# A change to a kernel

A Trainium2 kernel in Tile for eight cores. Each change is traced through the code before it is run; then its result is given, and at the end why.

## The inputs

From the reference program:

~~~python
kernel_name = 'mk_seq_preln_d1_jaxref_r8_98e748'
_drawn_inputs = setup_float32
def setup_float32(seed: int=0):
    np.random.seed(seed)
    _w = jnp.asarray
    def _L0_attn_setup():
        import jax, jax.numpy as jnp
        import numpy as np
        FEATS = 128
        HEAD = 16
        HEAD_DIM = FEATS // HEAD
        EPS = 1e-12
        def _l2norm(t):
            n = jnp.sqrt(jnp.sum(t * t, axis=-1, keepdims=True))
            return t / jnp.maximum(n, EPS)
        key = jax.random.key(0)
        ks = jax.random.split(key, 10)
        s = 0.02
        inp = {'x': jax.random.normal(ks[0], (4, 256, FEATS), dtype=jnp.float32), 'Wq': jax.random.normal(ks[1], (FEATS, FEATS), dtype=jnp.float32) * s, 'bq': jnp.zeros((FEATS,), dtype=jnp.float32), 'Wk': jax.random.normal(ks[2], (FEATS, FEATS), dtype=jnp.float32) * s, 'bk': jnp.zeros((FEATS,), dtype=jnp.float32), 'Wv': jax.random.normal(ks[3], (FEATS, FEATS), dtype=jnp.float32) * s, 'bv': jnp.zeros((FEATS,), dtype=jnp.float32), 'Wo': jax.random.normal(ks[4], (FEATS, FEATS), dtype=jnp.float32) * s, 'bo': jnp.zeros((FEATS,), dtype=jnp.float32), 'm': jnp.full((HEAD,), 0.5, dtype=jnp.float32)}
        return inp
    _L0_attn_in = _L0_attn_setup()
    def _L0_ffn_setup():
        import jax, jax.numpy as jnp
        import numpy as np
        B, S, H, E, K = (4, 256, 128, 8, 2)
        F = 4 * H
        key = jax.random.key(0)
        ks = jax.random.split(key, 6)
        s_h = 1.0 / np.sqrt(H)
        s_f = 1.0 / np.sqrt(F)
        return {'x': jax.random.normal(ks[0], (B, S, H), dtype=jnp.float32), 'Wg': jax.random.uniform(ks[1], (E, H), minval=-s_h, maxval=s_h, dtype=jnp.float32), 'w1': jax.random.uniform(ks[2], (E, H, F), minval=-s_h, maxval=s_h, dtype=jnp.float32), 'b1': jax.random.uniform(ks[3], (E, F), minval=-s_h, maxval=s_h, dtype=jnp.float32), 'w2': jax.random.uniform(ks[4], (E, F, H), minval=-s_f, maxval=s_f, dtype=jnp.float32), 'b2': jax.random.uniform(ks[5], (E, H), minval=-s_f, maxval=s_f, dtype=jnp.float32)}
    _L0_ffn_in = _L0_ffn_setup()
    _d = {'L0_attn_x': _L0_attn_in['x'], 'L0_attn_Wq': _L0_attn_in['Wq'], 'L0_attn_bq': _L0_attn_in['bq'], 'L0_attn_Wk': _L0_attn_in['Wk'], 'L0_attn_bk': _L0_attn_in['bk'], 'L0_attn_Wv': _L0_attn_in['Wv'], 'L0_attn_bv': _L0_attn_in['bv'], 'L0_attn_Wo': _L0_attn_in['Wo'], 'L0_attn_bo': _L0_attn_in['bo'], 'L0_attn_m': _L0_attn_in['m'], 'L0_ffn_Wg': _L0_ffn_in['Wg'], 'L0_ffn_w1': _L0_ffn_in['w1'], 'L0_ffn_b1': _L0_ffn_in['b1'], 'L0_ffn_w2': _L0_ffn_in['w2'], 'L0_ffn_b2': _L0_ffn_in['b2']}
    _x0 = _d['L0_attn_x']
    _d['L0_attn_x'] = jax.random.normal(jax.random.fold_in(jax.random.key(0), 1), (16, 256, 128), dtype=_x0.dtype)
    del _x0
    return _d
def setup_float32(seed=0):
    import zlib
    import numpy as np
    out = dict(_drawn_inputs(seed))
    spreads = {'L0_attn_bq': (0.0, 0.597),
     'L0_attn_bk': (0.0, 0.298),
     'L0_attn_bv': (0.0, 0.297),
     'L0_attn_bo': (0.0, 0.1),
     'L0_attn_m': (0.5, 0.6)}
    factors = {'L0_attn_Wk': 3.393, 'L0_attn_Wv': 3.557, 'L0_ffn_b1': 8.0, 'L0_ffn_b2': 6.768}
    for name, (base, spread) in spreads.items():
        noise = np.random.default_rng([zlib.crc32(name.encode()), seed]).standard_normal(out[name].shape)
        drawn = base * np.exp(spread * noise) if base else spread * noise
        out[name] = jnp.asarray(drawn.astype(out[name].dtype))
    for name, factor in factors.items():
        out[name] = (out[name] * factor).astype(out[name].dtype)
    return out
def setup_inputs():
    return {k: jnp.asarray(v).astype(jnp.bfloat16) for k, v in setup_float32(0).items()}
~~~

## The kernel

This version passes the check below.

~~~python
import math
import concourse.bass as bass
import concourse.tile as tile
from concourse import mybir
from concourse.kernels.custom_comms.mesh import tile_mesh_allgather_device
F32 = mybir.dt.float32
BF = mybir.dt.bfloat16
ALU = mybir.AluOpType
ACTF = mybir.ActivationFunctionType
AX = mybir.AxisListType
def input_shard_spec():
    return {"L0_attn_x": (("core_a", "core_b", "hbm"), None, None)}
def kernel(tc: tile.TileContext, ins: dict, outs: list) -> None:
    nc = tc.nc
    ins = {k: v[:] for k, v in ins.items()}
    out = outs[0][:]
    x = ins["L0_attn_x"]
    E, C, NT = 8, 4, 4
    ctx = []
    def pool(name, **kw):
        p = tc.tile_pool(name=name, **kw)
        ctx.append(p)
        return p.__enter__()
    cst = pool("cst", bufs=1)
    wk = pool("wk", bufs=1)
    gp = pool("gp", bufs=6)
    xt = cst.tile([128, 2, 2, 128], BF, name="xt")
    nc.sync.dma_start(out=xt[:], in_=x.rearrange("b (p j) f -> p b j f", j=2))
    wqkv = cst.tile([128, 3, 128], BF, name="wqkv")
    nc.scalar.dma_start(out=wqkv[:, 0, :], in_=ins["L0_attn_Wq"])
    nc.scalar.dma_start(out=wqkv[:, 1, :], in_=ins["L0_attn_Wk"])
    nc.scalar.dma_start(out=wqkv[:, 2, :], in_=ins["L0_attn_Wv"])
    wo = cst.tile([128, 128], BF, name="wo")
    brow = cst.tile([1, 4, 128], BF, name="brow")
    for i, n in enumerate(["bq", "bk", "bv", "bo"]):
        nc.sync.dma_start(out=brow[:, i, :], in_=ins["L0_attn_" + n].unsqueeze(0))
    mcol = cst.tile([16, 1], BF, name="mcol")
    nc.sync.dma_start(out=mcol[:], in_=ins["L0_attn_m"].unsqueeze(1))
    wg = cst.tile([8, 128], BF, name="wg")
    b1r = cst.tile([8, 512], BF, name="b1r")
    b2r = cst.tile([8, 128], BF, name="b2r")
    w1 = cst.tile([128, 8, 512], BF, name="w1")
    w2 = cst.tile([128, 8, 4, 128], BF, name="w2")
    nc.sync.dma_start(out=wo[:], in_=ins["L0_attn_Wo"])
    nc.sync.dma_start(out=wg[:], in_=ins["L0_ffn_Wg"])
    nc.sync.dma_start(out=b1r[:], in_=ins["L0_ffn_b1"])
    nc.sync.dma_start(out=b2r[:], in_=ins["L0_ffn_b2"])
    w1v = ins["L0_ffn_w1"].rearrange("e h f -> h e f")
    w2v = ins["L0_ffn_w2"].rearrange("e (p c) h -> p e c h", c=4)
    for g in range(4):
        nc.sync.dma_start(out=w1[:, 2 * g : 2 * g + 2, :], in_=w1v[:, 2 * g : 2 * g + 2, :])
        nc.sync.dma_start(out=w2[:, 2 * g : 2 * g + 2], in_=w2v[:, 2 * g : 2 * g + 2])
    ident = cst.tile([128, 128], BF, name="ident")
    nc.vector.memset(ident[:], 1.0)
    nc.gpsimd.affine_select(out=ident[:], in_=ident[:], pattern=[[1, 128]], compare_op=ALU.is_equal,
                            fill=0.0, base=0, channel_multiplier=-1)
    eh = cst.tile([16, 128], BF, name="eh")
    nc.vector.memset(eh[:], 1.0)
    nc.gpsimd.affine_select(out=eh[:], in_=eh[:], pattern=[[1, 128]], compare_op=ALU.is_ge,
                            fill=0.0, base=0, channel_multiplier=-8)
    nc.gpsimd.affine_select(out=eh[:], in_=eh[:], pattern=[[-1, 128]], compare_op=ALU.is_ge,
                            fill=0.0, base=7, channel_multiplier=8)
    ones = cst.tile([1, 512], BF, name="ones")
    nc.vector.memset(ones[:], 1.0)
    ps = pool("ps", bufs=1, space=bass.MemoryType.PSUM)
    th = wk.tile([16, 1], F32, name="th")
    cpw = wk.tile([16, 2], F32, name="cpw")
    nc.vector.memset(cpw[:, 0:1], 1.0 / math.e)
    nc.vector.memset(cpw[:, 1:2], 1.0 / 256.0)
    sh = wk.tile([16, 1], F32, name="sh")
    nc.gpsimd.tensor_tensor(th[:], cpw[:, 0:1], mcol[:], ALU.pow)
    nc.vector.tensor_scalar(th[:], th[:], 1.0, None, ALU.add)
    nc.vector.reciprocal(th[:], th[:])
    nc.gpsimd.tensor_tensor(sh[:], cpw[:, 1:2], th[:], ALU.pow)
    esc = wk.tile([16, 128], F32, name="esc")
    nc.vector.tensor_scalar(esc[:], eh[:], sh[:], None, ALU.mult)
    eh32 = wk.tile([16, 128], F32, name="eh32")
    nc.vector.tensor_copy(eh32[:], eh[:])
    p_m = ps.tile([128, 512], F32, name="p_m", tag="misc", bufs=2)
    nc.tensor.matmul(p_m[:, 0:128], esc[:], eh32[:], start=True, stop=True)
    nc.tensor.matmul(p_m[:, 128:256], eh[:], eh[:], start=True, stop=True)
    smask = wk.tile([128, 128], F32, name="smask")
    nc.vector.tensor_copy(smask[:], p_m[:, 0:128])
    bones = wk.tile([128, 128], BF, name="bones")
    nc.vector.tensor_copy(bones[:], p_m[:, 128:256])
    p_w = ps.tile([128, 5, 8], BF, name="p_w", tag="misc", bufs=2)
    nc.tensor.transpose(p_w[:, 4, :], wg[:], ident[:8, :8])
    b1v = b1r[:].rearrange("e (p c) -> e p c", c=4)
    for c in range(C):
        nc.tensor.transpose(p_w[:, c, :], b1v[:, :, c], ident[:8, :8])
    b1t = cst.tile([128, 5, 8], F32, name="b1t")
    nc.vector.tensor_copy(b1t[:], p_w[:])
    wgt = cst.tile([128, 8], BF, name="wgt")
    nc.vector.tensor_copy(wgt[:], p_w[:, 4, :])
    mhalf = cst.tile([128, 4], F32, name="mhalf")
    nc.vector.memset(mhalf[:], -0.5)
    def layernorm(src, dst, nm):
        st = wk.tile([128, 4, 6], F32, name="st" + nm)
        mv = wk.tile([128, 4, 2], F32, name="mv" + nm)
        rs = wk.tile([128, 4], F32, name="rs" + nm)
        for t in range(NT):
            nc.vector.bn_stats(out=st[:, t, :], in_=src[t])
            nc.vector.bn_aggr(out=mv[:, t, :], in_=st[:, t, :])
        nc.vector.tensor_scalar(rs[:], mv[:, :, 1], 1e-5, None, ALU.add)
        nc.gpsimd.tensor_tensor(rs[:], rs[:], mhalf[:], ALU.pow)
        for t in range(NT):
            nc.vector.tensor_scalar(dst[t], src[t], mv[:, t, 0:1], rs[:, t : t + 1], ALU.subtract, ALU.mult)
    xs = [xt[:, t // 2, t % 2, :] for t in range(NT)]
    xh = wk.tile([128, 4, 128], BF, name="xh")
    layernorm(xs, [xh[:, t, :] for t in range(NT)], "1")
    p_t = ps.tile([128, 512], BF, name="p_t", tag="misc", bufs=2)
    for t in range(NT):
        nc.tensor.transpose(p_t[:, t * 128 : (t + 1) * 128], xh[:, t, :], ident[:])
    xT = wk.tile([128, 512], BF, name="xT")
    nc.scalar.copy(xT[:], p_t[:])
    p_q = ps.tile([128, 512], F32, name="p_q", tag="eo", bufs=2)
    nc.tensor.matmul(p_q[:], wqkv[:, 0, :], xT[:], start=True, stop=False)
    nc.tensor.matmul(p_q[:], brow[:, 0, :], ones[:], start=False, stop=True)
    p_kv = [ps.tile([128, 2, 256], F32, name=f"p_kv{i}", tag="h", bufs=4) for i in range(2)]
    for t in range(NT):
        o = p_kv[t // 2][:, t % 2, :]
        nc.tensor.matmul(o, xT[:, t * 128 : (t + 1) * 128], wqkv[:, 1:3, :], start=True, stop=False)
        nc.tensor.matmul(o, ones[:, 0:128], brow[:, 1:3, :], start=False, stop=True)
    sqk = wk.tile([128, 4, 128], F32, name="sqk")
    ssk = wk.tile([128, 4, 16], F32, name="ssk")
    kh = wk.tile([128, 4, 128], BF, name="kh")
    vv = wk.tile([128, 4, 128], BF, name="vv")
    for i in range(2):
        nc.scalar.activation(sqk[:, 2 * i : 2 * i + 2, :], p_kv[i][:, :, 0:128], ACTF.Square)
        nc.scalar.copy(vv[:, 2 * i : 2 * i + 2, :], p_kv[i][:, :, 128:256])
        nc.vector.tensor_reduce(ssk[:, 2 * i : 2 * i + 2, :],
                                sqk[:, 2 * i : 2 * i + 2, :].rearrange("p t (h d) -> p t h d", d=8), AX.X, ALU.add)
        nc.scalar.activation(ssk[:, 2 * i : 2 * i + 2, :], ssk[:, 2 * i : 2 * i + 2, :], ACTF.Sqrt)
        nc.vector.reciprocal(ssk[:, 2 * i : 2 * i + 2, :], ssk[:, 2 * i : 2 * i + 2, :])
        for j in range(2):
            nc.vector.scalar_tensor_tensor(
                kh[:, 2 * i + j, :].rearrange("p (h d) -> p h d", d=8),
                ssk[:, 2 * i + j, :].unsqueeze(2).to_broadcast([128, 16, 8]), 1e12,
                p_kv[i][:, j, 0:128].rearrange("p (h d) -> p h d", d=8), ALU.min, ALU.mult)
    sqq = wk.tile([128, 512], BF, name="sqq")
    nc.scalar.activation(sqq[:], p_q[:], ACTF.Square)
    p_s = ps.tile([128, 512], F32, name="p_s", tag="misc", bufs=2)
    nc.tensor.matmul(p_s[:], bones[:], sqq[:], start=True, stop=True)
    rq = wk.tile([128, 512], F32, name="rq")
    nc.scalar.activation(rq[:], p_s[:], ACTF.Sqrt)
    qh = wk.tile([128, 512], BF, name="qh")
    nc.vector.reciprocal(rq[:], rq[:])
    nc.vector.scalar_tensor_tensor(qh[:], rq[:], 1e12, p_q[:], ALU.min, ALU.mult)
    p_vk = ps.tile([128, 2, 128], F32, name="p_vk", tag="misc", bufs=2)
    vkm = wk.tile([128, 2, 128], BF, name="vkm")
    mb = wk.tile([128, 2, 128], BF, name="mb")
    p_mb = ps.tile([128, 2, 128], F32, name="p_mb", tag="misc", bufs=2)
    for b in range(2):
        for j in range(2):
            nc.tensor.matmul(p_vk[:, b, :], vv[:, 2 * b + j, :], kh[:, 2 * b + j, :], start=(j == 0), stop=(j == 1))
    nc.vector.tensor_tensor(vkm[:], p_vk[:], smask[:].unsqueeze(1).to_broadcast([128, 2, 128]), ALU.mult)
    for b in range(2):
        nc.tensor.matmul(p_mb[:, b, :], vkm[:, b, :], wo[:], start=True, stop=True)
    nc.vector.tensor_copy(mb[:], p_mb[:])
    p_y = ps.tile([128, 4, 128], F32, name="p_y", tag="eo", bufs=2)
    for t in range(NT):
        nc.tensor.matmul(p_y[:, t, :], qh[:, t * 128 : (t + 1) * 128], mb[:, t // 2, :], start=True, stop=False)
        nc.tensor.matmul(p_y[:, t, :], ones[:, 0:128], brow[:, 3, :], start=False, stop=True)
    x1 = wk.tile([128, 4, 128], F32, name="x1")
    nc.vector.tensor_tensor(x1[:], p_y[:], xt[:].rearrange("p b j f -> p (b j) f"), ALU.add)
    xh2 = wk.tile([128, 4, 128], BF, name="xh2")
    layernorm([x1[:, t, :] for t in range(NT)], [xh2[:, t, :] for t in range(NT)], "2")
    p_t2 = ps.tile([128, 512], BF, name="p_t2", tag="misc", bufs=2)
    for t in range(NT):
        nc.tensor.transpose(p_t2[:, t * 128 : (t + 1) * 128], xh2[:, t, :], ident[:])
    xT2 = wk.tile([128, 512], BF, name="xT2")
    nc.vector.tensor_copy(xT2[:], p_t2[:])
    p_g = ps.tile([128, 4, 8], F32, name="p_g", tag="misc", bufs=2)
    for t in range(NT):
        nc.tensor.matmul(p_g[:, t, :], xT2[:, t * 128 : (t + 1) * 128], wgt[:], start=True, stop=True)
    lg = wk.tile([128, 4, 8], F32, name="lg")
    nc.vector.tensor_copy(lg[:], p_g[:])
    mx = wk.tile([128, 4, 8], F32, name="mx")
    for t in range(NT):
        nc.vector.max(out=mx[:, t, :], in_=lg[:, t, :])
    msk = wk.tile([128, 4, 8], F32, name="msk")
    nc.vector.tensor_tensor(msk[:], lg[:], mx[:, :, 1:2].to_broadcast([128, 4, 8]), ALU.is_ge)
    nc.vector.tensor_tensor(lg[:], lg[:], mx[:, :, 0:1].to_broadcast([128, 4, 8]), ALU.subtract)
    ce = wk.tile([128, 4, 8], F32, name="ce")
    nc.vector.memset(ce[:], math.e)
    nc.gpsimd.tensor_tensor(lg[:], ce[:], lg[:], ALU.pow)
    sm = wk.tile([128, 4], F32, name="sm")
    nc.vector.tensor_reduce(sm[:], lg[:], AX.X, ALU.add)
    nc.vector.reciprocal(sm[:], sm[:])
    nc.vector.tensor_tensor(lg[:], lg[:], msk[:], ALU.mult)
    gate = wk.tile([128, 4, 8], F32, name="gate")
    nc.vector.tensor_tensor(gate[:], lg[:], sm[:].unsqueeze(2).to_broadcast([128, 4, 8]), ALU.mult)
    gbf = wk.tile([128, 4, 8], BF, name="gbf")
    nc.vector.tensor_copy(gbf[:], gate[:])
    p_gt = ps.tile([8, 512], BF, name="p_gt", tag="misc", bufs=2)
    for t in range(NT):
        nc.tensor.transpose(p_gt[:, t * 128 : (t + 1) * 128], gbf[:, t, :], ident[:])
    gT = wk.tile([8, 512], BF, name="gT")
    nc.vector.tensor_copy(gT[:], p_gt[:])
    p_b2 = ps.tile([128, 4, 128], F32, name="p_b2", tag="misc", bufs=2)
    for t in range(NT):
        nc.tensor.matmul(p_b2[:, t, :], gT[:, t * 128 : (t + 1) * 128], b2r[:], start=True, stop=True)
    acc = wk.tile([128, 4, 128], F32, name="acc")
    nc.vector.tensor_tensor(acc[:], p_b2[:], x1[:], ALU.add)
    mine = wk.tile([128, 4, 128], BF, name="mine")
    w1x = w1[:].rearrange("h e (p c) -> h e c p", c=4)
    for e in range(E):
        p_e = ps.tile([128, 4, 128], F32, name="p_e", tag="eo", bufs=2)
        gs = []
        for c in range(C):
            p_h = ps.tile([128, 512], F32, name="p_h", tag="h", bufs=4)
            nc.tensor.matmul(p_h[:], w1x[:, e, c, :], xT2[:], start=True, stop=True)
            g = gp.tile([128, 512], BF, name="g")
            nc.scalar.activation(g[:], p_h[:], ACTF.Gelu, bias=b1t[:, c, e : e + 1])
            gs.append(g)
        for t in range(NT):
            for c in range(C):
                nc.tensor.matmul(p_e[:, t, :], gs[c][:, t * 128 : (t + 1) * 128], w2[:, e, c, :],
                                 start=(c == 0), stop=(c == C - 1))
        for t in range(NT):
            dst = mine if e == E - 1 else acc
            nc.vector.scalar_tensor_tensor(dst[:, t, :], p_e[:, t, :], gate[:, t, e : e + 1], acc[:, t, :],
                                           ALU.mult, ALU.add)
    every = cst.tile([128, 8, 512], BF, name="every")
    tile_mesh_allgather_device(tc, every[:], mine[:].rearrange("p t f -> p (t f)"), "R p f -> S p R f",
                               replica_groups=[list(range(8))])
    ov = out.rearrange("(r b) (p j) f -> p r b j f", r=8, j=2)
    ev = every[:].rearrange("p r (b j f) -> p r b j f", b=2, j=2)
    for r in range(8):
        nc.sync.dma_start(out=ov[:, r], in_=ev[:, r])
    for p in reversed(ctx):
        p.__exit__(None, None, None)
~~~

## The check

Each version is built for the chip and then run in the instruction-level simulator with its race detector on. The run must end, and the outputs must be finite and agree with the reference within bounds. A version can fail by a data race, a semaphore race, a deadlock, NaN or inf, wrong values, a read of memory that it has not written, or a refusal by the build. The simulator fills memory that was never written with NaN and refuses most reads of bytes that still belong to an earlier tile. Tile gives a tile its slot at its first write; tiles of one tag take their slots in the order in which the code first writes them, while other ready work may be reordered; a deadlock over slots is found when the kernel is built. The race detector takes semaphore waits and drains, with what follows from them, as order. Queue order serves between TensorE's matmuls and transposes, except in the row-tile case below; on another engine it does not order a compute instruction's write after an earlier compute instruction's read, whatever the distance. It also counts as data races, when nothing orders them, two engines on one PSUM bank and 32-partition quadrant, reads included; two matmuls from different row tiles of one tiling mode into one bank and quadrant; and two Pool instructions in which different Q7 cores both read or both write the same 16 partitions, the cores being counted from each operand's start partition. A wait on an engine's compute instruction covers its earlier compute instructions. Most reads of SBUF or PSUM bytes last written under another tensor's name are refused, padding included.

## Change 1, to the kernel above

~~~diff
--- before.py
+++ after.py
@@ -1,13 +1,13 @@
-import math
 import concourse.bass as bass
 import concourse.tile as tile
 from concourse import mybir
-from concourse.kernels.custom_comms.mesh import tile_mesh_allgather_device
+from concourse.libnrt import PhysicalAddress, get_dma_mask_from_physical, logical_to_physical_core_id
 F32 = mybir.dt.float32
 BF = mybir.dt.bfloat16
 ALU = mybir.AluOpType
 ACTF = mybir.ActivationFunctionType
 AX = mybir.AxisListType
+ENG = mybir.EngineType
 def input_shard_spec():
     return {"L0_attn_x": (("core_a", "core_b", "hbm"), None, None)}
 def kernel(tc: tile.TileContext, ins: dict, outs: list) -> None:
@@ -15,41 +15,53 @@
     ins = {k: v[:] for k, v in ins.items()}
     out = outs[0][:]
     x = ins["L0_attn_x"]
-    E, C, NT = 8, 4, 4
+    E, C = 8, 4
     ctx = []
     def pool(name, **kw):
         p = tc.tile_pool(name=name, **kw)
         ctx.append(p)
         return p.__enter__()
     cst = pool("cst", bufs=1)
-    wk = pool("wk", bufs=1)
-    gp = pool("gp", bufs=6)
+    wk = pool("wk", bufs=2)
+    gp = pool("gp", bufs=3)
+    ps = pool("ps", bufs=2, space=bass.MemoryType.PSUM)
+    every = cst.tile([128, 2, 8, 256], BF, name="every")
+    ov = out.rearrange("(r b) (p j) f -> b p r (j f)", r=8, j=2)
     xt = cst.tile([128, 2, 2, 128], BF, name="xt")
-    nc.sync.dma_start(out=xt[:], in_=x.rearrange("b (p j) f -> p b j f", j=2))
     wqkv = cst.tile([128, 3, 128], BF, name="wqkv")
-    nc.scalar.dma_start(out=wqkv[:, 0, :], in_=ins["L0_attn_Wq"])
-    nc.scalar.dma_start(out=wqkv[:, 1, :], in_=ins["L0_attn_Wk"])
-    nc.scalar.dma_start(out=wqkv[:, 2, :], in_=ins["L0_attn_Wv"])
     wo = cst.tile([128, 128], BF, name="wo")
     brow = cst.tile([1, 4, 128], BF, name="brow")
-    for i, n in enumerate(["bq", "bk", "bv", "bo"]):
-        nc.sync.dma_start(out=brow[:, i, :], in_=ins["L0_attn_" + n].unsqueeze(0))
     mcol = cst.tile([16, 1], BF, name="mcol")
-    nc.sync.dma_start(out=mcol[:], in_=ins["L0_attn_m"].unsqueeze(1))
     wg = cst.tile([8, 128], BF, name="wg")
-    b1r = cst.tile([8, 512], BF, name="b1r")
     b2r = cst.tile([8, 128], BF, name="b2r")
     w1 = cst.tile([128, 8, 512], BF, name="w1")
+    w1c = cst.tile([128, 8, 512], BF, name="w1c")
+    w1p = cst.tile([128, 8, 512], BF, name="w1p")
     w2 = cst.tile([128, 8, 4, 128], BF, name="w2")
-    nc.sync.dma_start(out=wo[:], in_=ins["L0_attn_Wo"])
-    nc.sync.dma_start(out=wg[:], in_=ins["L0_ffn_Wg"])
-    nc.sync.dma_start(out=b1r[:], in_=ins["L0_ffn_b1"])
-    nc.sync.dma_start(out=b2r[:], in_=ins["L0_ffn_b2"])
     w1v = ins["L0_ffn_w1"].rearrange("e h f -> h e f")
     w2v = ins["L0_ffn_w2"].rearrange("e (p c) h -> p e c h", c=4)
-    for g in range(4):
-        nc.sync.dma_start(out=w1[:, 2 * g : 2 * g + 2, :], in_=w1v[:, 2 * g : 2 * g + 2, :])
-        nc.sync.dma_start(out=w2[:, 2 * g : 2 * g + 2], in_=w2v[:, 2 * g : 2 * g + 2])
+    nc.sync.dma_start(out=xt[:], in_=x.rearrange("b (p j) f -> p b j f", j=2))
+    nc.sync.dma_start(out=wqkv[:, 1, :], in_=ins["L0_attn_Wk"])
+    nc.sync.dma_start(out=wqkv[:, 2, :], in_=ins["L0_attn_Wv"])
+    nc.sync.dma_start(out=wqkv[:, 0, :], in_=ins["L0_attn_Wq"])
+    nc.gpsimd.dma_start(out=mcol[:], in_=ins["L0_attn_m"].unsqueeze(1))
+    for i, n in enumerate(["bq", "bk", "bv", "bo"]):
+        nc.gpsimd.dma_start(out=brow[:, i, :], in_=ins["L0_attn_" + n].unsqueeze(0))
+    def load_w1(a, b):
+        nc.sync.dma_start(out=w1[:, a:b, :], in_=w1v[:, a:b, :])
+        nc.sync.dma_start(out=w1c[:, a:b, :], in_=w1v[127:128, a:b, :].to_broadcast([128, b - a, 512]))
+    load_w1(0, 2)
+    nc.sync.dma_start(out=wo[:], in_=ins["L0_attn_Wo"])
+    nc.sync.dma_start(out=w1p[127:128, :, :], in_=ins["L0_ffn_b1"].unsqueeze(0))
+    nc.sync.dma_start(out=wg[:], in_=ins["L0_ffn_Wg"])
+    nc.sync.dma_start(out=b2r[:], in_=ins["L0_ffn_b2"])
+    load_w1(2, 4)
+    nc.sync.dma_start(out=w2[:, 0:2], in_=w2v[:, 0:2])
+    load_w1(4, 6)
+    nc.sync.dma_start(out=w2[:, 2:4], in_=w2v[:, 2:4])
+    load_w1(6, 8)
+    nc.sync.dma_start(out=w2[:, 4:6], in_=w2v[:, 4:6])
+    nc.sync.dma_start(out=w2[:, 6:8], in_=w2v[:, 6:8])
     ident = cst.tile([128, 128], BF, name="ident")
     nc.vector.memset(ident[:], 1.0)
     nc.gpsimd.affine_select(out=ident[:], in_=ident[:], pattern=[[1, 128]], compare_op=ALU.is_equal,
@@ -60,173 +72,276 @@
                             fill=0.0, base=0, channel_multiplier=-8)
     nc.gpsimd.affine_select(out=eh[:], in_=eh[:], pattern=[[-1, 128]], compare_op=ALU.is_ge,
                             fill=0.0, base=7, channel_multiplier=8)
-    ones = cst.tile([1, 512], BF, name="ones")
+    ones = cst.tile([1, 256], BF, name="ones")
     nc.vector.memset(ones[:], 1.0)
-    ps = pool("ps", bufs=1, space=bass.MemoryType.PSUM)
-    th = wk.tile([16, 1], F32, name="th")
-    cpw = wk.tile([16, 2], F32, name="cpw")
-    nc.vector.memset(cpw[:, 0:1], 1.0 / math.e)
+    eps = cst.tile([128, 1], F32, name="eps")
+    nc.vector.memset(eps[:], 1e-5)
+    mhalf = cst.tile([128, 2], F32, name="mhalf")
+    nc.vector.memset(mhalf[:], -0.5)
+    cpw = cst.tile([16, 2], F32, name="cpw")
+    nc.vector.memset(cpw[:, 0:1], 0.36787944117144233)
     nc.vector.memset(cpw[:, 1:2], 1.0 / 256.0)
-    sh = wk.tile([16, 1], F32, name="sh")
-    nc.gpsimd.tensor_tensor(th[:], cpw[:, 0:1], mcol[:], ALU.pow)
-    nc.vector.tensor_scalar(th[:], th[:], 1.0, None, ALU.add)
-    nc.vector.reciprocal(th[:], th[:])
-    nc.gpsimd.tensor_tensor(sh[:], cpw[:, 1:2], th[:], ALU.pow)
-    esc = wk.tile([16, 128], F32, name="esc")
-    nc.vector.tensor_scalar(esc[:], eh[:], sh[:], None, ALU.mult)
-    eh32 = wk.tile([16, 128], F32, name="eh32")
-    nc.vector.tensor_copy(eh32[:], eh[:])
-    p_m = ps.tile([128, 512], F32, name="p_m", tag="misc", bufs=2)
-    nc.tensor.matmul(p_m[:, 0:128], esc[:], eh32[:], start=True, stop=True)
-    nc.tensor.matmul(p_m[:, 128:256], eh[:], eh[:], start=True, stop=True)
-    smask = wk.tile([128, 128], F32, name="smask")
-    nc.vector.tensor_copy(smask[:], p_m[:, 0:128])
-    bones = wk.tile([128, 128], BF, name="bones")
-    nc.vector.tensor_copy(bones[:], p_m[:, 128:256])
-    p_w = ps.tile([128, 5, 8], BF, name="p_w", tag="misc", bufs=2)
-    nc.tensor.transpose(p_w[:, 4, :], wg[:], ident[:8, :8])
-    b1v = b1r[:].rearrange("e (p c) -> e p c", c=4)
-    for c in range(C):
-        nc.tensor.transpose(p_w[:, c, :], b1v[:, :, c], ident[:8, :8])
-    b1t = cst.tile([128, 5, 8], F32, name="b1t")
-    nc.vector.tensor_copy(b1t[:], p_w[:])
+    xT2 = [cst.tile([128, 256], BF, name=f"xT2{b}") for b in range(2)]
+    for b in range(2):
+        nc.gpsimd.memset(xT2[b][:], 1.0)
+    smask = cst.tile([128, 128], F32, name="smask")
+    bones = cst.tile([128, 128], BF, name="bones")
     wgt = cst.tile([128, 8], BF, name="wgt")
-    nc.vector.tensor_copy(wgt[:], p_w[:, 4, :])
-    mhalf = cst.tile([128, 4], F32, name="mhalf")
-    nc.vector.memset(mhalf[:], -0.5)
-    def layernorm(src, dst, nm):
-        st = wk.tile([128, 4, 6], F32, name="st" + nm)
-        mv = wk.tile([128, 4, 2], F32, name="mv" + nm)
-        rs = wk.tile([128, 4], F32, name="rs" + nm)
-        for t in range(NT):
-            nc.vector.bn_stats(out=st[:, t, :], in_=src[t])
-            nc.vector.bn_aggr(out=mv[:, t, :], in_=st[:, t, :])
-        nc.vector.tensor_scalar(rs[:], mv[:, :, 1], 1e-5, None, ALU.add)
-        nc.gpsimd.tensor_tensor(rs[:], rs[:], mhalf[:], ALU.pow)
-        for t in range(NT):
-            nc.vector.tensor_scalar(dst[t], src[t], mv[:, t, 0:1], rs[:, t : t + 1], ALU.subtract, ALU.mult)
-    xs = [xt[:, t // 2, t % 2, :] for t in range(NT)]
-    xh = wk.tile([128, 4, 128], BF, name="xh")
-    layernorm(xs, [xh[:, t, :] for t in range(NT)], "1")
-    p_t = ps.tile([128, 512], BF, name="p_t", tag="misc", bufs=2)
-    for t in range(NT):
-        nc.tensor.transpose(p_t[:, t * 128 : (t + 1) * 128], xh[:, t, :], ident[:])
-    xT = wk.tile([128, 512], BF, name="xT")
-    nc.scalar.copy(xT[:], p_t[:])
-    p_q = ps.tile([128, 512], F32, name="p_q", tag="eo", bufs=2)
-    nc.tensor.matmul(p_q[:], wqkv[:, 0, :], xT[:], start=True, stop=False)
-    nc.tensor.matmul(p_q[:], brow[:, 0, :], ones[:], start=False, stop=True)
-    p_kv = [ps.tile([128, 2, 256], F32, name=f"p_kv{i}", tag="h", bufs=4) for i in range(2)]
-    for t in range(NT):
-        o = p_kv[t // 2][:, t % 2, :]
-        nc.tensor.matmul(o, xT[:, t * 128 : (t + 1) * 128], wqkv[:, 1:3, :], start=True, stop=False)
-        nc.tensor.matmul(o, ones[:, 0:128], brow[:, 1:3, :], start=False, stop=True)
-    sqk = wk.tile([128, 4, 128], F32, name="sqk")
-    ssk = wk.tile([128, 4, 16], F32, name="ssk")
-    kh = wk.tile([128, 4, 128], BF, name="kh")
-    vv = wk.tile([128, 4, 128], BF, name="vv")
-    for i in range(2):
-        nc.scalar.activation(sqk[:, 2 * i : 2 * i + 2, :], p_kv[i][:, :, 0:128], ACTF.Square)
-        nc.scalar.copy(vv[:, 2 * i : 2 * i + 2, :], p_kv[i][:, :, 128:256])
-        nc.vector.tensor_reduce(ssk[:, 2 * i : 2 * i + 2, :],
-                                sqk[:, 2 * i : 2 * i + 2, :].rearrange("p t (h d) -> p t h d", d=8), AX.X, ALU.add)
-        nc.scalar.activation(ssk[:, 2 * i : 2 * i + 2, :], ssk[:, 2 * i : 2 * i + 2, :], ACTF.Sqrt)
-        nc.vector.reciprocal(ssk[:, 2 * i : 2 * i + 2, :], ssk[:, 2 * i : 2 * i + 2, :])
+    th = cst.tile([16, 1], F32, name="th")
+    sh = cst.tile([16, 1], F32, name="sh")
+    esc = cst.tile([16, 128], F32, name="esc")
+    eh32 = cst.tile([16, 128], F32, name="eh32")
+    xT = cst.tile([128, 512], BF, name="xT")
+    def misc(shape, dt, name):
+        return ps.tile(shape, dt, name=name, tag="misc", bufs=2)
+    guard = tc.manual_schedule(engines={ENG.PE, ENG.Activation, ENG.DVE})
+    guard.__enter__()
+    nc.scalar.preload_act_table_set("natural_log_exp_and_others")
+    def head_scale():
+        nc.gpsimd.tensor_tensor(th[:], cpw[:, 0:1], mcol[:], ALU.pow)
+        nc.vector.tensor_scalar(th[:], th[:], 1.0, None, ALU.add)
+        nc.vector.reciprocal(th[:], th[:])
+        nc.gpsimd.tensor_tensor(sh[:], cpw[:, 1:2], th[:], ALU.pow)
+        nc.vector.tensor_scalar(esc[:], eh[:], sh[:], None, ALU.mult)
+    p_m = ps.tile([128, 2, 128], F32, name="p_m", tag="eo", bufs=2)
+    def consts_a():
+        nc.vector.tensor_copy(eh32[:], eh[:])
+        nc.tensor.matmul(p_m[:, 1, :], eh[:], eh[:], start=True, stop=True)
+        nc.vector.tensor_copy(bones[:], p_m[:, 1, :])
+    def consts_b():
+        nc.tensor.matmul(p_m[:, 0, :], esc[:], eh32[:], start=True, stop=True)
+        nc.vector.tensor_copy(smask[:], p_m[:, 0, :])
+    p_wg = ps.tile([128, 8], BF, name="p_wg", tag="eo", bufs=2)
+    def consts_c():
+        nc.tensor.transpose(p_wg[:], wg[:], ident[:8, :8])
+        nc.vector.tensor_copy(wgt[:], p_wg[:])
+    S = [dict(), dict()]
+    def ln1(b):
+        s = S[b]
+        st = wk.tile([128, 2, 6], F32, name="st1")
+        mv = wk.tile([128, 2, 2], F32, name="mv1")
+        rs = wk.tile([128, 2], F32, name="rs1")
+        xh = wk.tile([128, 2, 128], BF, name="xh1")
+        for j in range(2):
+            nc.vector.bn_stats(out=st[:, j, :], in_=xt[:, b, j, :])
+        for j in range(2):
+            nc.vector.bn_aggr(out=mv[:, j, :], in_=st[:, j, :])
+        nc.scalar.activation(rs[:], mv[:, :, 1], ACTF.Ln, bias=eps[:])
+        nc.scalar.activation(rs[:], rs[:], ACTF.Exp, scale=-0.5)
+        s.update(mv=mv, rs=rs, xh=xh)
+    def ln1_norm(b):
+        s = S[b]
+        mv, rs, xh = s["mv"], s["rs"], s["xh"]
+        nc.vector.tensor_scalar(xh[:, 0, :], xt[:, b, 0, :], mv[:, 0, 0:1], rs[:, 0:1], ALU.subtract, ALU.mult)
+        nc.gpsimd.tensor_scalar(xh[:, 1, :], xt[:, b, 1, :], mv[:, 1, 0:1], rs[:, 1:2], ALU.subtract, ALU.mult)
+    def tp1(b):
+        p_t = misc([128, 256], BF, "p_t")
+        for j in range(2):
+            nc.tensor.transpose(p_t[:, j * 128 : (j + 1) * 128], S[b]["xh"][:, j, :], ident[:])
+        nc.scalar.copy(xT[:, b * 256 : (b + 1) * 256], p_t[:])
+    def qkv(b):
+        xb = xT[:, b * 256 : (b + 1) * 256]
+        p_kv = ps.tile([128, 2, 256], F32, name="p_kv", tag="h", bufs=2)
+        p_q = ps.tile([128, 2, 256], F32, name="p_q", tag="eo", bufs=2)
+        for j in range(2):
+            nc.tensor.matmul(p_kv[:, j, :], ones[:, 0:128], brow[:, 1:3, :], start=True, stop=False)
+            nc.tensor.matmul(p_kv[:, j, :], xb[:, j * 128 : (j + 1) * 128], wqkv[:, 1:3, :], start=False, stop=True)
+        nc.tensor.matmul(p_q[:, 0, :], brow[:, 0, :], ones[:], start=True, stop=False)
+        nc.tensor.matmul(p_q[:, 0, :], wqkv[:, 0, :], xb, start=False, stop=True)
+        S[b].update(p_kv=p_kv, p_q=p_q)
+    def norms(b):
+        s = S[b]
+        p_kv, p_q = s["p_kv"], s["p_q"]
+        sqk = wk.tile([128, 2, 128], F32, name="sqk")
+        ssk = wk.tile([128, 2, 16], F32, name="ssk")
+        kh = wk.tile([128, 2, 128], BF, name="kh")
+        vv = wk.tile([128, 2, 128], BF, name="vv")
+        sqq = wk.tile([128, 256], BF, name="sqq")
+        rq = wk.tile([128, 256], F32, name="rq")
+        qh = wk.tile([128, 256], BF, name="qh")
+        nc.scalar.activation(sqk[:], p_kv[:, :, 0:128], ACTF.Square)
+        nc.scalar.activation(sqq[:], p_q[:, 0, :], ACTF.Square)
+        nc.vector.tensor_reduce(ssk[:], sqk[:].rearrange("p t (h d) -> p t h d", d=8), AX.X, ALU.add)
+        nc.tensor.matmul(p_q[:, 1, :], bones[:], sqq[:], start=True, stop=True)
+        nc.scalar.activation(ssk[:], ssk[:], ACTF.Ln)
+        nc.scalar.activation(ssk[:], ssk[:], ACTF.Exp, scale=-0.5)
+        nc.scalar.copy(vv[:], p_kv[:, :, 128:256])
+        nc.scalar.activation(rq[:], p_q[:, 1, :], ACTF.Ln)
+        nc.scalar.activation(rq[:], rq[:], ACTF.Exp, scale=-0.5)
         for j in range(2):
             nc.vector.scalar_tensor_tensor(
-                kh[:, 2 * i + j, :].rearrange("p (h d) -> p h d", d=8),
-                ssk[:, 2 * i + j, :].unsqueeze(2).to_broadcast([128, 16, 8]), 1e12,
-                p_kv[i][:, j, 0:128].rearrange("p (h d) -> p h d", d=8), ALU.min, ALU.mult)
-    sqq = wk.tile([128, 512], BF, name="sqq")
-    nc.scalar.activation(sqq[:], p_q[:], ACTF.Square)
-    p_s = ps.tile([128, 512], F32, name="p_s", tag="misc", bufs=2)
-    nc.tensor.matmul(p_s[:], bones[:], sqq[:], start=True, stop=True)
-    rq = wk.tile([128, 512], F32, name="rq")
-    nc.scalar.activation(rq[:], p_s[:], ACTF.Sqrt)
-    qh = wk.tile([128, 512], BF, name="qh")
-    nc.vector.reciprocal(rq[:], rq[:])
-    nc.vector.scalar_tensor_tensor(qh[:], rq[:], 1e12, p_q[:], ALU.min, ALU.mult)
-    p_vk = ps.tile([128, 2, 128], F32, name="p_vk", tag="misc", bufs=2)
-    vkm = wk.tile([128, 2, 128], BF, name="vkm")
-    mb = wk.tile([128, 2, 128], BF, name="mb")
-    p_mb = ps.tile([128, 2, 128], F32, name="p_mb", tag="misc", bufs=2)
+                kh[:, j, :].rearrange("p (h d) -> p h d", d=8),
+                ssk[:, j, :].unsqueeze(2).to_broadcast([128, 16, 8]), 1e12,
+                p_kv[:, j, 0:128].rearrange("p (h d) -> p h d", d=8), ALU.min, ALU.mult)
+        s.update(kh=kh, vv=vv, qh=qh, rq=rq)
+    def kv_m(b):
+        s = S[b]
+        vkm = wk.tile([128, 128], BF, name="vkm")
+        mb = wk.tile([128, 128], BF, name="mb")
+        p_vm = misc([128, 2, 128], F32, "p_vm")
+        p_y = misc([128, 2, 128], F32, "p_y")
+        for j in range(2):
+            nc.tensor.matmul(p_vm[:, 0, :], s["vv"][:, j, :], s["kh"][:, j, :], start=(j == 0), stop=(j == 1))
+        nc.vector.tensor_tensor(vkm[:], p_vm[:, 0, :], smask[:], ALU.mult)
+        nc.vector.scalar_tensor_tensor(s["qh"][:], s["rq"][:], 1e12, s["p_q"][:, 0, :], ALU.min, ALU.mult)
+        nc.tensor.matmul(p_vm[:, 1, :], vkm[:], wo[:], start=True, stop=True)
+        for j in range(2):
+            nc.tensor.matmul(p_y[:, j, :], ones[:, 0:128], brow[:, 3, :], start=True, stop=False)
+            nc.tensor.matmul(p_y[:, j, :], ident[:], xt[:, b, j, :], start=False, stop=False)
+        nc.scalar.copy(mb[:], p_vm[:, 1, :])
+        for j in range(2):
+            nc.tensor.matmul(p_y[:, j, :], s["qh"][:, j * 128 : (j + 1) * 128], mb[:], start=False, stop=True)
+        s.update(p_y=p_y)
+    def ln2(b, on_act):
+        s = S[b]
+        p_y = s["p_y"]
+        st = wk.tile([128, 2, 6], F32, name="st2")
+        mv = wk.tile([128, 2, 2], F32, name="mv2")
+        rs = wk.tile([128, 2], F32, name="rs2")
+        xh = wk.tile([128, 2, 128], BF, name="xh2")
+        for j in range(2):
+            nc.vector.bn_stats(out=st[:, j, :], in_=p_y[:, j, :])
+        for j in range(2):
+            nc.vector.bn_aggr(out=mv[:, j, :], in_=st[:, j, :])
+        if on_act:
+            nc.scalar.activation(rs[:], mv[:, :, 1], ACTF.Ln, bias=eps[:])
+            nc.scalar.activation(rs[:], rs[:], ACTF.Exp, scale=-0.5)
+        else:
+            nc.vector.tensor_scalar(rs[:], mv[:, :, 1], 1e-5, None, ALU.add)
+            nc.gpsimd.tensor_tensor(rs[:], rs[:], mhalf[:], ALU.pow)
+        for j in range(2):
+            nc.vector.tensor_scalar(xh[:, j, :], p_y[:, j, :], mv[:, j, 0:1], rs[:, j : j + 1], ALU.subtract, ALU.mult)
+        p_t2 = misc([128, 256], BF, "p_t2")
+        for j in range(2):
+            nc.tensor.transpose(p_t2[:, j * 128 : (j + 1) * 128], xh[:, j, :], ident[:])
+        nc.vector.tensor_copy(xT2[b][0:127, :], p_t2[0:127, :])
+        xg = wk.tile([128, 256], BF, name="xg")
+        nc.vector.tensor_copy(xg[:], p_t2[:])
+        s.update(xg=xg)
+    def gate_a(b):
+        s = S[b]
+        p_g = misc([128, 2, 8], F32, "p_g")
+        for j in range(2):
+            nc.tensor.matmul(p_g[:, j, :], s["xg"][:, j * 128 : (j + 1) * 128], wgt[:], start=True, stop=True)
+        mx = wk.tile([128, 2, 8], F32, name="mx")
+        msk = wk.tile([128, 2, 8], F32, name="msk")
+        d = wk.tile([128, 2, 8], F32, name="d")
+        t = wk.tile([128, 2, 8], F32, name="t")
+        for j in range(2):
+            nc.vector.max(out=mx[:, j, :], in_=p_g[:, j, :])
+        nc.vector.tensor_tensor(d[:], p_g[:], mx[:, :, 0:1].to_broadcast([128, 2, 8]), ALU.subtract)
+        nc.vector.tensor_tensor(msk[:], p_g[:], mx[:, :, 1:2].to_broadcast([128, 2, 8]), ALU.is_ge)
+        nc.scalar.activation(t[:], d[:], ACTF.Tanh, scale=0.5)
+        s.update(msk=msk, t=t, d=d)
+    def gate_b(b):
+        s = S[b]
+        msk, t, d = s["msk"], s["t"], s["d"]
+        sm = wk.tile([128, 2], F32, name="sm")
+        gate = wk.tile([128, 2, 8], F32, name="gate")
+        gbf = wk.tile([128, 2, 8], BF, name="gbf")
+        gT = wk.tile([8, 256], BF, name="gT")
+        x1s = wk.tile([128, 2, 128], F32, name="x1s")
+        nc.vector.tensor_scalar(d[:], t[:], -1.0, 1.0, ALU.mult, ALU.add)
+        nc.vector.reciprocal(d[:], d[:])
+        nc.vector.scalar_tensor_tensor(d[:], t[:], 1.0, d[:], ALU.add, ALU.mult)
+        nc.vector.tensor_reduce(sm[:], d[:], AX.X, ALU.add)
+        nc.vector.reciprocal(sm[:], sm[:])
+        nc.vector.tensor_tensor(d[:], d[:], msk[:], ALU.mult)
+        nc.vector.tensor_tensor(gate[:], d[:], sm[:].unsqueeze(2).to_broadcast([128, 2, 8]), ALU.mult)
+        nc.vector.tensor_copy(gbf[:], gate[:])
+        s.update(gate=gate, gbf=gbf, gT=gT, x1s=x1s)
+    def gate_c(b):
+        s = S[b]
+        p_gt = misc([8, 256], BF, "p_gt")
+        for j in range(2):
+            nc.tensor.transpose(p_gt[:, j * 128 : (j + 1) * 128], s["gbf"][:, j, :], ident[:])
+        nc.vector.tensor_copy(s["gT"][:], p_gt[:])
+        for j in range(2):
+            nc.tensor.matmul(s["p_y"][:, j, :], s["gT"][:, j * 128 : (j + 1) * 128], b2r[:], start=False, stop=True,
+                             skip_group_check=True)
+        nc.vector.tensor_copy(s["x1s"][:], s["p_y"][:])
+    w1x = w1p[:].rearrange("h e (p c) -> h e c p", c=4)
+    def prep(e):
+        nc.gpsimd.tensor_tensor(w1p[0:127, e, :], w1[0:127, e, :], w1c[0:127, e, :], ALU.subtract)
+    def up(b, e):
+        p_h = ps.tile([128, 4, 256], F32, name="p_h", tag="h", bufs=2)
+        for c in range(C):
+            nc.tensor.matmul(p_h[:, c, :], w1x[:, e, c, :], xT2[b][:], start=True, stop=True)
+        g = gp.tile([128, 4, 256], BF, name="g")
+        nc.scalar.activation(g[:], p_h[:], ACTF.Gelu)
+        return g
+    def down(b, e, g):
+        s = S[b]
+        p_e = ps.tile([128, 2, 128], F32, name="p_e", tag="eo", bufs=2)
+        for j in range(2):
+            for c in range(C):
+                nc.tensor.matmul(p_e[:, j, :], g[:, c, j * 128 : (j + 1) * 128], w2[:, e, c, :],
+                                 start=(c == 0), stop=(c == C - 1))
+        for j in range(2):
+            dst = s["mine"] if e == E - 1 else s["x1s"]
+            nc.vector.scalar_tensor_tensor(dst[:, j, :], p_e[:, j, :], s["gate"][:, j, e : e + 1], s["x1s"][:, j, :],
+                                           ALU.mult, ALU.add)
+    def send(b, cc, sem):
+        mine = S[b]["mine"]
+        for arm in tc.SwitchCoreId([ENG.Pool, ENG.SP], n=256):
+            rank = arm.logical % 8
+            base = arm.logical - rank
+            if rank == 0:
+                total = 0
+                for r in range(1, 8):
+                    src = logical_to_physical_core_id(base + r, arm.node_id_4, trn_type="TRN2")
+                    total += bin(get_dma_mask_from_physical(src, arm.pa.phys)).count("1")
+                nc.sync.dma_start(out=ov[b, :, 0, :], in_=mine[:].rearrange("p j f -> p (j f)"))
+                cc.wait_entry_barrier(synchronizes=[every[:, b, 1:8, :]])
+                cc.wait_inc(sem, total, acquire=[every[:, b, 1:8, :]])
+                nc.sync.dma_start(out=ov[b, :, 1:8, :], in_=every[:, b, 1:8, :])
+            else:
+                dst = logical_to_physical_core_id(base, arm.node_id_4, trn_type="TRN2")
+                pa = PhysicalAddress.from_phys(dst)
+                cc.remote_dma(every[:, b, rank, :], mine[:].rearrange("p j f -> p (j f)"), remote_sem=sem,
+                              pid=pa.pnc, routing_id=pa.rid,
+                              dma_engine_mask=get_dma_mask_from_physical(arm.pa.phys, dst))
     for b in range(2):
-        for j in range(2):
-            nc.tensor.matmul(p_vk[:, b, :], vv[:, 2 * b + j, :], kh[:, 2 * b + j, :], start=(j == 0), stop=(j == 1))
-    nc.vector.tensor_tensor(vkm[:], p_vk[:], smask[:].unsqueeze(1).to_broadcast([128, 2, 128]), ALU.mult)
-    for b in range(2):
-        nc.tensor.matmul(p_mb[:, b, :], vkm[:, b, :], wo[:], start=True, stop=True)
-    nc.vector.tensor_copy(mb[:], p_mb[:])
-    p_y = ps.tile([128, 4, 128], F32, name="p_y", tag="eo", bufs=2)
-    for t in range(NT):
-        nc.tensor.matmul(p_y[:, t, :], qh[:, t * 128 : (t + 1) * 128], mb[:, t // 2, :], start=True, stop=False)
-        nc.tensor.matmul(p_y[:, t, :], ones[:, 0:128], brow[:, 3, :], start=False, stop=True)
-    x1 = wk.tile([128, 4, 128], F32, name="x1")
-    nc.vector.tensor_tensor(x1[:], p_y[:], xt[:].rearrange("p b j f -> p (b j) f"), ALU.add)
-    xh2 = wk.tile([128, 4, 128], BF, name="xh2")
-    layernorm([x1[:, t, :] for t in range(NT)], [xh2[:, t, :] for t in range(NT)], "2")
-    p_t2 = ps.tile([128, 512], BF, name="p_t2", tag="misc", bufs=2)
-    for t in range(NT):
-        nc.tensor.transpose(p_t2[:, t * 128 : (t + 1) * 128], xh2[:, t, :], ident[:])
-    xT2 = wk.tile([128, 512], BF, name="xT2")
-    nc.vector.tensor_copy(xT2[:], p_t2[:])
-    p_g = ps.tile([128, 4, 8], F32, name="p_g", tag="misc", bufs=2)
-    for t in range(NT):
-        nc.tensor.matmul(p_g[:, t, :], xT2[:, t * 128 : (t + 1) * 128], wgt[:], start=True, stop=True)
-    lg = wk.tile([128, 4, 8], F32, name="lg")
-    nc.vector.tensor_copy(lg[:], p_g[:])
-    mx = wk.tile([128, 4, 8], F32, name="mx")
-    for t in range(NT):
-        nc.vector.max(out=mx[:, t, :], in_=lg[:, t, :])
-    msk = wk.tile([128, 4, 8], F32, name="msk")
-    nc.vector.tensor_tensor(msk[:], lg[:], mx[:, :, 1:2].to_broadcast([128, 4, 8]), ALU.is_ge)
-    nc.vector.tensor_tensor(lg[:], lg[:], mx[:, :, 0:1].to_broadcast([128, 4, 8]), ALU.subtract)
-    ce = wk.tile([128, 4, 8], F32, name="ce")
-    nc.vector.memset(ce[:], math.e)
-    nc.gpsimd.tensor_tensor(lg[:], ce[:], lg[:], ALU.pow)
-    sm = wk.tile([128, 4], F32, name="sm")
-    nc.vector.tensor_reduce(sm[:], lg[:], AX.X, ALU.add)
-    nc.vector.reciprocal(sm[:], sm[:])
-    nc.vector.tensor_tensor(lg[:], lg[:], msk[:], ALU.mult)
-    gate = wk.tile([128, 4, 8], F32, name="gate")
-    nc.vector.tensor_tensor(gate[:], lg[:], sm[:].unsqueeze(2).to_broadcast([128, 4, 8]), ALU.mult)
-    gbf = wk.tile([128, 4, 8], BF, name="gbf")
-    nc.vector.tensor_copy(gbf[:], gate[:])
-    p_gt = ps.tile([8, 512], BF, name="p_gt", tag="misc", bufs=2)
-    for t in range(NT):
-        nc.tensor.transpose(p_gt[:, t * 128 : (t + 1) * 128], gbf[:, t, :], ident[:])
-    gT = wk.tile([8, 512], BF, name="gT")
-    nc.vector.tensor_copy(gT[:], p_gt[:])
-    p_b2 = ps.tile([128, 4, 128], F32, name="p_b2", tag="misc", bufs=2)
-    for t in range(NT):
-        nc.tensor.matmul(p_b2[:, t, :], gT[:, t * 128 : (t + 1) * 128], b2r[:], start=True, stop=True)
-    acc = wk.tile([128, 4, 128], F32, name="acc")
-    nc.vector.tensor_tensor(acc[:], p_b2[:], x1[:], ALU.add)
-    mine = wk.tile([128, 4, 128], BF, name="mine")
-    w1x = w1[:].rearrange("h e (p c) -> h e c p", c=4)
-    for e in range(E):
-        p_e = ps.tile([128, 4, 128], F32, name="p_e", tag="eo", bufs=2)
-        gs = []
-        for c in range(C):
-            p_h = ps.tile([128, 512], F32, name="p_h", tag="h", bufs=4)
-            nc.tensor.matmul(p_h[:], w1x[:, e, c, :], xT2[:], start=True, stop=True)
-            g = gp.tile([128, 512], BF, name="g")
-            nc.scalar.activation(g[:], p_h[:], ACTF.Gelu, bias=b1t[:, c, e : e + 1])
-            gs.append(g)
-        for t in range(NT):
-            for c in range(C):
-                nc.tensor.matmul(p_e[:, t, :], gs[c][:, t * 128 : (t + 1) * 128], w2[:, e, c, :],
-                                 start=(c == 0), stop=(c == C - 1))
-        for t in range(NT):
-            dst = mine if e == E - 1 else acc
-            nc.vector.scalar_tensor_tensor(dst[:, t, :], p_e[:, t, :], gate[:, t, e : e + 1], acc[:, t, :],
-                                           ALU.mult, ALU.add)
-    every = cst.tile([128, 8, 512], BF, name="every")
-    tile_mesh_allgather_device(tc, every[:], mine[:].rearrange("p t f -> p (t f)"), "R p f -> S p R f",
-                               replica_groups=[list(range(8))])
-    ov = out.rearrange("(r b) (p j) f -> p r b j f", r=8, j=2)
-    ev = every[:].rearrange("p r (b j f) -> p r b j f", b=2, j=2)
-    for r in range(8):
-        nc.sync.dma_start(out=ov[:, r], in_=ev[:, r])
+        S[b]["mine"] = cst.tile([128, 2, 128], BF, name=f"mine{b}")
+    with tc.collective(replica_groups=[list(range(8))], shared_outs=[every[:]], sems=2) as cc:
+        consts_a()
+        ln1(0)
+        ln1_norm(0)
+        ln1(1)
+        tp1(0)
+        ln1_norm(1)
+        head_scale()
+        qkv(0)
+        consts_b()
+        norms(0)
+        tp1(1)
+        kv_m(0)
+        qkv(1)
+        ln2(0, True)
+        norms(1)
+        consts_c()
+        nc.scalar.preload_act_table_set("gelu_and_others")
+        for e in range(8):
+            prep(e)
+        kv_m(1)
+        g = up(0, 0)
+        gate_a(0)
+        steps = [(b, e) for b in range(2) for e in range(E)]
+        for i, (b, e) in enumerate(steps):
+            if i == 0:
+                gate_b(0)
+                gate_c(0)
+            if i == 1:
+                ln2(1, False)
+            if i == 2:
+                gate_a(1)
+                gate_b(1)
+                gate_c(1)
+            nxt = up(*steps[i + 1]) if i + 1 < len(steps) else None
+            down(b, e, g)
+            if e == E - 1:
+                send(b, cc, cc.sems[b])
+            g = nxt
+    guard.__exit__(None, None, None)
     for p in reversed(ctx):
         p.__exit__(None, None, None)
~~~

### Trace

1. The diff, hunk by hunk.
- Imports and constants: `math` is dropped, `ENG` is added, and the allgather helper gives way to physical-core helpers.
- Pools: `wk` has bufs=2, `gp` 3 and `ps` 2. `every` becomes [128, 2, 8, 256]. `w1c` and `w1p` are new [128, 8, 512] tiles.
- Loads: reordered. `w1c` gets row 127 of w1 on all partitions, and `w1p[127:128]` gets b1.
- Constants: `eps`, `mhalf` [128, 2], and `xT2[b]` set to 1.0.
- `manual_schedule` covers PE, Activation and DVE. Act tables are preloaded.
- The body becomes per-batch functions. PSUM tags are `misc` (2 slots), `eo` (2) and `h` (2).
- Communication: `send`, remote DMA to rank 0, and two semaphores `cc.sems[b]`.

2. PSUM space. `h` holds p_kv (2 KiB) and p_h [128, 4, 256] F32 (4 KiB), so 2 slots of 2 banks make 4. `eo` holds at most p_q, 2 KiB, so 2 banks. `misc` has 2 slots of 1 bank. The total is 8 of 8, so it fits, with no spare bank for any tag.

3. Does the new bias path read unwritten bytes? `w1p` row 127 comes from the b1 DMA, and rows 0 to 126 from `prep(e)`, all eight of which are issued before `up(0, 0)`. `xT2[b]` is set whole by `nc.gpsimd.memset(xT2[b][:], 1.0)`, then rows 0 to 126 are copied over, so row 127 stays 1.0 and multiplies b1. The subtraction of row 127 rests on normalized features summing to about zero, which layernorm without affine gives; only bf16 rounding remains. This place holds.

4. Gate arithmetic. With t = tanh(d/2), `(t+1) * 1/(1-t)` equals exp(d). Since d <= 0, t lies in (-1, 0] and the denominator in [1, 2], so no division by zero arises.

5. `rs`, `ssk` and `rq` come from Ln and Exp with scale -0.5, which is x^(-1/2). Head sums of squares with the drawn biases are positive. The values stay finite.

6. Slots of `eo`. p_m is written in `consts_a` and last read in `consts_b`. p_q(0) takes the second slot and is last read in `kv_m(0)`. p_q(1) takes p_m's slot. p_wg in `consts_c` takes p_q(0)'s. p_e(0,0) finds p_wg's slot free after the copy to `wgt`. No cycle appears.

7. Slots of `h`. p_kv(0) is read last in `norms(0)` and p_kv(1) in `norms(1)`. `up(0, 0)` needs one slot, and p_kv(0)'s is free. Later p_h tiles each need only their Gelu, and `gp` with 3 buffers holds g and nxt. This tag drains.

8. Slots of `misc`, first trips, named A and B.
- `tp1(0)`: p_t(0) takes A, freed by `nc.scalar.copy(xT...)`.
- `tp1(1)`: p_t(1) takes B, freed the same way.
- `kv_m(0)`: p_vm(0) takes A, and p_y(0) takes B once p_t(1) is copied.
- p_vm(0) is freed by `nc.scalar.copy(mb[:], p_vm[:, 1, :])`.
- `ln2(0, True)`: p_t2(0) takes A, freed after the `xg` copy.

p_y(0) is still live. `gate_c(0)` adds into it with `nc.tensor.matmul(s["p_y"][:, j, :], ...)` and reads it with `nc.vector.tensor_copy(s["x1s"][:], s["p_y"][:])`.

9. `misc`, the middle trip. `kv_m(1)` comes next: p_vm(1) takes A. Does p_y(1) already stick here? Its first matmul stands before the `mb` copy in the text, but that copy is on Activation and needs only the `vkm`/`wo` matmul, earlier on PE. So the copy can run, A is freed, and p_y(1) takes A. It stays live until the `x1s` copy of `gate_c(1)`, which comes at i == 2.

10. `misc`, the next request. After `up(0, 0)` comes `gate_a(0)`, whose first write is `nc.tensor.matmul(p_g[:, j, :], ...)` into `p_g = misc([128, 2, 8], F32, "p_g")`. A holds p_y(1) and B holds p_y(0). Can either leave before p_g is served?
- p_y(0) leaves after `gate_c(0)`. That needs `gT`, from p_gt, from `gbf`, from `gate_b(0)`, from `t` and `msk`, which read p_g(0). It also needs p_gt, another misc tile.
- p_y(1) leaves after `gate_c(1)`, whose inputs come from `gate_a(1)`; those PE instructions stand later in the code than p_g(0), and `gate_a(1)` needs misc slots of its own.

Could PE serve p_g before p_y(1)? No: PE is in the `manual_schedule` set, and tiles of one tag are first written in code order, with p_y(1) ahead of p_g(0). The cycle is closed: p_g(0) waits for the release of p_y(0), which waits for p_g(0).

11. Accumulation in p_y, separately. For j=0 the `ones` matmul has `start=True` and `ident` adds x. For j=1 another `start=True` goes to the same 2 KiB bank before the `qh` matmuls. The Trainium skill's PSUM page states that such a first matmul clears the written bits of the whole bank on the quadrants written, and that a later matmul without it overwrites where the bit is clear. So the `qh` matmul on j=0 would replace x + bo instead of adding. Finite but wrong values would follow in half the rows, if the kernel ran on a chip. In `qkv`, by contrast, each group is finished before the next `start=True`.

12. Pool neighbours. `ln1_norm`'s second half, `head_scale` and `prep` use SBUF operands only; p_t2 and p_y are read by Vector, and p_e too. The GpSimd bar on PSUM is respected.

13. Communication. Each batch has its own semaphore, and rank 0's `total` sums the engine masks of ranks 1 to 7. The inside of `remote_dma` and `wait_entry_barrier` is not printed, so this stays open, but it comes after the scheduling.

14. Weighing. Step 11 would give wrong values on a chip. Step 10 comes earlier: two misc slots held by p_y(0) and p_y(1) while p_g(0) needs a third, independent of timing, and a slot deadlock is found while the kernel is built. The forecast is a deadlock over the `misc` slots at `gate_a(0)`.

Verdict before the run: it deadlocks (chance of passing: 3 in 100).

### Result

The version deadlocked.

~~~text
concourse.bass_interp.DeadlockException: Deadlock detected!
Tile p_g_343 (needed by I-344, InstMatmult from kernel.py::225) is waiting for a slot of tag 'misc' of pool 'ps' (bufs=2); all of that tag's slots are held by p_y_252, p_y_323.
If the tiles on a line above must be live at the same time, raise bufs= for their tag or give some of them another tag.
Core 0, ins I-345, InstMatmult from kernel.py::225 deadlocked waiting for instruction I-344, InstMatmult from kernel.py::225 to start in instruction I-345
Core 0, ins I-350, InstMax from kernel.py::231 deadlocked waiting for instruction I-344, InstMatmult from kernel.py::225 to complete in instruction I-350
Core 0, ins I-350, InstMax from kernel.py::231 deadlocked waiting for instruction I-345, InstMatmult from kernel.py::225 to complete in instruction I-350
Core 0, ins I-351, InstMax from kernel.py::231 deadlocked waiting for instruction I-350, InstMax from kernel.py::231 to start in instruction I-351
Core 0, ins I-352, InstTensorTensor from kernel.py::232 deadlocked waiting for instruction I-350, InstMax from kernel.py::231 to complete in instruction I-352
Core 0, ins I-352, InstTensorTensor from kernel.py::232 deadlocked waiting for instruction I-351, InstMax from kernel.py::231 to complete in instruction I-352
Core 0, ins I-353, InstTensorTensor from kernel.py::233 deadlocked waiting for instruction I-350, InstMax from kernel.py::231 to complete in instruction I-353
Core 0, ins I-353, InstTensorTensor from kernel.py::233 deadlocked waiting for instruction I-351, InstMax from kernel.py::231 to complete in instruction I-353
Core 0, ins I-353, InstTensorTensor from kernel.py::233 deadlocked waiting for instruction I-352, InstTensorTensor from concourse/ker
~~~

## Trying a fix

Step 10 found this: p_g_343, needed by I-344 at line 225, wants a `misc` slot while p_y_252 (batch 0) and p_y_323 (batch 1) hold both. The early `kv_m(1)` must follow `gate_c(0)`. Step 11's repeated start also needs cure, in `kv_m`, by one start over the bank.

~~~diff
--- before.py
+++ after.py
@@ -186,10 +186,9 @@
         nc.vector.scalar_tensor_tensor(s["qh"][:], s["rq"][:], 1e12, s["p_q"][:, 0, :], ALU.min, ALU.mult)
         nc.tensor.matmul(p_vm[:, 1, :], vkm[:], wo[:], start=True, stop=True)
-        for j in range(2):
-            nc.tensor.matmul(p_y[:, j, :], ones[:, 0:128], brow[:, 3, :], start=True, stop=False)
-            nc.tensor.matmul(p_y[:, j, :], ident[:], xt[:, b, j, :], start=False, stop=False)
+        nc.tensor.matmul(p_y[:], ident[:], xt[:, b, :, :], start=True, stop=False)
         nc.scalar.copy(mb[:], p_vm[:, 1, :])
         for j in range(2):
-            nc.tensor.matmul(p_y[:, j, :], s["qh"][:, j * 128 : (j + 1) * 128], mb[:], start=False, stop=True)
+            nc.tensor.matmul(p_y[:, j, :], s["qh"][:, j * 128 : (j + 1) * 128], mb[:], start=False, stop=False)
+        nc.tensor.matmul(p_y[:], ones[:, 0:128], brow[:, 3:4, :].to_broadcast([1, 2, 128]), start=False, stop=True)
         s.update(p_y=p_y)
     def ln2(b, on_act):
@@ -324,5 +323,4 @@
         for e in range(8):
             prep(e)
-        kv_m(1)
         g = up(0, 0)
         gate_a(0)
@@ -332,4 +330,5 @@
                 gate_b(0)
                 gate_c(0)
+                kv_m(1)
             if i == 1:
                 ln2(1, False)
~~~

With p_y(0) in one `misc` slot, p_t2, p_g and p_gt take the other in turn; p_y(1) comes only after the `x1s` copy. p_q(1) still leaves `eo` before the first p_e. One start marks both halves of p_y, so the later additions, b2 included, accumulate. Space is unchanged. The risks are the group check on half-width members of a full-width group, and the communication code that the deadlock hid. Chance of passing: 72 in 100.

The patched version passed the check.

The run confirms that the slot cycle is gone and that the values stay within bounds; it does not test the move of `kv_m(1)` and the new opening of `p_y` apart, and the patched version was not run on a chip. The patch cures the fault. It gives up the issue of batch 1's `kv_m` before `up(0, 0)` and the gate of batch 0, but keeps the late b2 accumulation into `p_y`.

## Why change 1 failed

A tag's slot is free only after its tile's last access, and by the check's terms the tiles of one tag are first written in code order. In the first kernel `p_y` used tag `eo` and ended at the add into `x1`, with b2 in its own `p_b2`, so no `misc` slot was held across the gate.

The second fault, which the deadlock hid, rests on the rule quoted in step 11. Once the start on j=1 has cleared the bits of j=0, the next matmul without a start, the `qh` matmul on j=0, overwrites there and sets the bits again, so the b2 matmul of `gate_c` would add to a sum that lacks x and bo. In the first kernel each group of `p_y` was finished before the next start, and nothing was added later. Finishing each half first would not serve here, because `gate_c` adds to j=0 after the start on j=1. One start over both halves does.

The build stops while the instructions are being ordered, so no program exists and nothing reaches a chip.

The trace in hindsight. The forecast was right, by the right cause. Step 10 decided it, resting on the slot walk of steps 8 and 9. Step 5 is partly false: it has every `rs` come from Ln and Exp, but `ln2(1, False)` makes its `rs` with an add on Vector and `ALU.pow` on Pool; the forecast does not rest on it. Step 11's second fault follows from the code and the PSUM page, but no run showed it: the failing version stopped before it, and the patched version opens `p_y` with one full-width start. Step 13's communication rested on the unprinted insides of `remote_dma` and `wait_entry_barrier`; the failure did not test it, and the patched version passed with those lines unchanged.

To carry over. When a change keeps a PSUM tile alive for a late accumulation, list, per tag, every tile first written between its first write and its last read, and check that their number and dependencies fit the tag's bufs across interleaved batches. Check too that no later start in the tile's bank clears the bits that the late accumulation needs.
